# A change to a kernel

A Trainium2 kernel in raw Bass. Each change is traced through the code before it is run; then its result is given, and at the end why.

## The inputs

From the reference program:

~~~python
kernel_name = 'mk_adaln_d2_jaxref_r8_0104d7'
~~~

The reference program's inputs, by name, type and shape:

~~~text
L0_attn_x: float32 [8, 512, 128]
L0_attn_Wqkv: float32 [128, 384]
L0_attn_Wproj: float32 [128, 128]
L0_attn_bproj: float32 [128]
L0_attn_alpha: float32 [16]
L0_attn_beta: float32 [16]
L0_attn_gamma: float32 [16]
L0_attn_A: float32 [4, 16, 16]
L0_attn_Wphi1: float32 [4, 16, 8]
L0_attn_bphi1: float32 [4, 8]
L0_attn_Wphi2: float32 [4, 8, 2]
L0_attn_bphi2: float32 [4, 2]
L0_attn_Wpsi1: float32 [4, 16, 16]
L0_attn_bpsi1: float32 [4, 16]
L0_attn_ln_g: float32 [4, 16]
L0_attn_ln_b: float32 [4, 16]
L0_attn_Wpsi2: float32 [4, 16, 2]
L0_attn_bpsi2: float32 [4, 2]
L0_attn_mixing: float32 [4]
L0_attn_temp_scale: float32 []
L0_ffn_router_kernel_DE: float32 [128, 8]
L0_ffn_kernel_gating_EDF: float32 [8, 128, 256]
L0_ffn_kernel_up_EDF: float32 [8, 128, 256]
L0_ffn_kernel_down_EFD: float32 [8, 256, 128]
L0_c: float32 [8, 128]
L0_wmod: float32 [128, 768]
L1_attn_w_qkv: float32 [384, 128]
L1_attn_w_out: float32 [128, 128]
L1_attn_b_out: float32 [128]
L1_ffn_router_w: float32 [32, 128]
L1_ffn_router_bias: float32 [32]
L1_ffn_gate_w: float32 [32, 128, 128]
L1_ffn_up_w: float32 [32, 128, 128]
L1_ffn_down_w: float32 [32, 128, 128]
L1_ffn_sgate_w: float32 [512, 128]
L1_ffn_sup_w: float32 [512, 128]
L1_ffn_sdown_w: float32 [128, 512]
L1_c: float32 [8, 128]
L1_wmod: float32 [128, 768]
~~~

## The kernel

This version passes the check below. Parts that the changes do not touch are left out, as marked.

~~~python
from contextlib import ExitStack
import concourse.bass as bass
from concourse import mybir
F32 = mybir.dt.float32
F32R = mybir.dt.float32r
U32 = mybir.dt.uint32
ALU = mybir.AluOpType
ACT = mybir.ActivationFunctionType
AX = mybir.AxisListType
P = 128
NH = 16
HD = P // NH
HG = 4
NG = NH // HG
TOK = 512
NT = TOK // P
TEMPERATURE = 0.72
EPS = 1e-5
EXPERTS = [8, 32]
PER_EXPERT = [2, 1]
SHARED = [0, 4]
TOPK = [2, 4]
CHUNKS = [EXPERTS[l] * PER_EXPERT[l] + SHARED[l] for l in range(2)]
SHIFT_ROWS = 2
COPY0 = 8
M_SA, M_CA, M_GA, M_GAB, M_SB, M_CB, M_GB, M_PER = 0, 1, 2, 3, 4, 5, 6, 7
M_VAL = 14
# ... lines 28 to 43 stand in the diff
C_HEAD = 264
C_RQ, C_RK = 280, 296
C_RT = 312
C_BM = 440
C_IOTA = 504
C_SEL = 536
C_COLS = 568
# ... lines 51 to 55 left out
A_Q, A_K, A_V, A_O, A_COLS = 0, 512, 1024, 1152, 1280
def kernel_body(nc, xT, attw, alpha, beta, modw, consts, kaw, ffg, ffu, ffd0, ffg1, ffu1, ffd1,
                                 router0, router1, rbias, outT):
    NB = xT.shape[0]
    ctx = ExitStack()
    with ctx:
        def sb(name, shape, dt=F32):
# ... lines 63 to 75 stand in the diff
        rb = sb("rb", [P, EXPERTS[1]])
        MC = max(CHUNKS)
        whi = sb("whi", [P, 2, MC, P], F32R)
        wlo = sb("wlo", [P, 2, MC, P], F32R)
        wdn = sb("wdn", [P, MC, P])
        modb = sb("modb", [P, NB, M_COLS])
        mbn = sb("mbn", [P, 2])
# ... lines 83 to 86 left out
        msgn = sb("msgn", [P, 2, 2, NB])
        hsum = sb("hsum", [P, NB])
        kd = sb("kd", [P, 2, NB, NH])
        xn = sb("xn", [P, TOK])
        xa = sb("xa", [P, TOK])
        xe = sb("xe", [P, TOK])
        xc = sb("xc", [P, TOK])
        sq = sb("sq", [P, TOK])
# ... lines 95 to 101 stand in the diff
        pr = sb("pr", [P, P_TILES, TOK])
        stage = pr[:, :, :].rearrange("p a c -> p (a c)")
        alph = stage[:, 3 * TOK:4 * TOK]
        kw = xa[:, 0:K_COLS]
        kt = stage[:, 4 * TOK:4 * TOK + 14 * P].rearrange("p (a b) -> p a b", b=P)
        qst = sb("qst", [P, 3, TOK], F32R)
        kst = sb("kst", [P, 2, TOK])
        hit = sb("hit", [P, 2, TOK], F32R)
        kz = sb("kz", [P, KZ_SLOTS, HG, TOK], F32R)
        vx = sb("vx", [P, NT, NH, 32])
        mx = sb("mx", [P, NG, NT, HG])
# ... lines 113 to 122 left out
        r2 = sb("r2", [P, NT])
# ... lines 124 to 128 left out
        wd = sb("wd", [P, NT, P])
        c_in = sem("c_in")
        w_in = sem("w_in")
        g_in = sem("g_in")
# ... lines 133 to 135 left out
        pdve = sem("pdve")
        pact = sem("pact")
        ppe = sem("ppe")
        lmean = sem("lmean")
        lcent = sem("lcent")
        lsq = sem("lsq")
        lvar = sem("lvar")
        llog = sem("llog")
        lrs = sem("lrs")
        lnorm = sem("lnorm")
        lh = sem("lh")
        lsum = sem("lsum")
        scaled = sem("scaled")
        N_CONST = 9
        block = ctx.enter_context(nc.Block())
        PE_MOD, PE_QM, PE_QK, PE_P1, PE_AX, PE_PS, PE_MU, PE_VAR, PE_PH, PE_PSI, PE_KA = range(1, 12)
        ACT_SILU, ACT_ABS, ACT_PH1, ACT_VAR, ACT_RS, ACT_GELU = range(1, 7)
        D_HM, D_KD, D_QK, D_AX, D_PS, D_SQ, D_LNG, D_TERM, D_ALL = (
            PRE["hm"], PRE["kd"], PRE["qk"], PRE["ax"], PRE["psi"], PRE["sq"], PRE["lng"], PRE["term"], PRE["all"])
        def sems(l):
# ... lines 156 to 168 stand in the diff
        def pieces(l):
            return [(m, c0, min(PIECE, CHUNKS[l] - c0)) for m in range(2) for c0 in range(0, CHUNKS[l], PIECE)]
        def split_count(l, n):
            return l * len(pieces(0)) + n
        def staged(n):
            return ebuf[:, n % 4, :]
        srcx = [xT, x1T]
        dstx = [x1T, outT]
        STK = [("k", 0), ("q", 0), ("v", 0)] + [(w, t) for t in range(1, NG) for w in "kq"]
# ... lines 178 to 180 left out
        def at(b, per, k):
            reg, off = b
            return off * per + k if reg is None else reg * per + (off * per + k)
        def index(b):
            reg, off = b
            return off if reg is None else reg + off
        def is_batch(b, k):
            return b[0] is None and b[1] == k
# ... lines 189 to 294 stand in the diff
                    first = n == 0 and kind in ("k_mm", "k_hi", "k_lo", "q_mm", "q_hi", "q_lo", "v_mm", "v_copy")
                    if first or kind in N_KINDS:
                        ln, b = following
                    elif kind in X_KINDS:
                        ln, b = l, experts
                    else:
                        ln, b = l, attention
                    emit(ln, kind, n, b)
            phase(0, None, None, (0, (None, 0)))
            for l in range(2):
                phase(l, (None, 0), None, (l, (None, 1)), True)
                before(l, (None, 1))
                with eng.Fori(1, NB - 1) as i:
                    before(l, (i, 0))
                    phase(l, (i, 0), (i, -1), (l, (i, 1)))
                before(l, (None, NB - 1))
                phase(l, (None, NB - 1), (None, NB - 2), None)
                phase(l, None, (None, NB - 1), (1, (None, 0)) if l == 0 else None)
        @block.sync
        def _(sp):
            sp.dma_start(cst[:, :], consts).then_inc(c_in, 16)
            sp.dma_start(kw, kaw).then_inc(c_in, 16)
            for l in range(2):
                sp.dma_start(stage[:, l * 768:(l + 1) * 768], modw[l]).then_inc(c_in, 16)
            sp.dma_start(aw[:, :], attw[0]).then_inc(c_in, 16)
            sp.dma_start(alph, alpha.partition_broadcast(P)).then_inc(c_in, 16)
            sp.dma_start(bet[:, :], beta.partition_broadcast(P)).then_inc(c_in, 16)
            sp.dma_start(rw[0][:, :], router0).then_inc(c_in, 16)
            sp.dma_start(rw[1][:, :], router1).then_inc(c_in, 16)
            sp.dma_start(rb[:, :], rbias.partition_broadcast(P)).then_inc(w_in, 16)
            sp.dma_start(xn[:, :], xT[0, :, :]).then_inc(px_in, 16)
            with sp.Fori(1, NB) as i:
# ... lines 327 to 332 stand in the diff
                    sp.wait_ge(S[0]["x_out"], at(b, 16, 16))
                    sp.wait_ge(S[0]["cent0"], NB)
                sp.dma_start(xn[:, :], srcx[l][index(b), :, :]).then_inc(S[l]["xn_in"], 16)
            def load_attention(l, b):
                wait(sp, S[l]["xa1"], at(b, 1, 0))
                if l == 1:
                    sp.wait_ge(S[0]["x_out"], at(b, 16, 16))
                    sp.wait_ge(S[0]["xa1"], NB)
                sp.dma_start(xa[:, :], srcx[l][index(b), :, :]).then_inc(S[l]["xa_in"], 16)
# ... lines 342 to 376 stand in the diff
            s0.then_inc(zero_p, 1)
            nc.gpsimd.memset(vx[:, :, :, :], 0.0).then_inc(zero_p, 1)
            pool.wait_ge(zero_p, 2)
# ... lines 380 to 402 stand in the diff
            pe.wait_ge(c_in, 16 * N_CONST)
            pe.wait_ge(pact, ACT_SILU)
            for l in range(2):
                for j in range(6):
                    last = mm(ps[:, 0, (l * 6 + j) * NB:(l * 6 + j + 1) * NB],
                              stage[:, l * 768 + j * P:l * 768 + (j + 1) * P], sc[:, l, :], start=True, stop=True)
            last.then_inc(ppe, 1)
            def moments(i):
                pe.wait_ge(px_in, i * 16 + 16)
                wait(pe, lcent, i)
                mm(ps[:, 6, :], ones, xn[:, :], start=True, stop=True).then_inc(lmean, 1)
                pe.wait_ge(lsq, i + 1)
                wait(pe, llog, i)
                mm(ps[:, 7, :], ones, sq[:, :], start=True, stop=True).then_inc(lvar, 1)
# ... lines 417 to 419 left out
            pe.wait_ge(pdve, D_HM)
# ... lines 421 to 423 left out
            for n, c in enumerate((C_RQ, C_RK)):
                last = mm(ps[0:16, 2, 0:P], cst[:, c:c + 16], kd[:, n, :, :].rearrange("p a b -> p (a b)"),
# ... lines 426 to 443 left out
            misc = [S[0]["cent0"], 0]
            def take(semaphore, value):
                wait(pe, *misc)
                misc[:] = [semaphore, value]
            def emit(l, kind, n, b):
                s = S[l]
                E, NCH = EXPERTS[l], CHUNKS[l]
                EC = E * PER_EXPERT[l]
# ... lines 452 to 460 left out
                elif kind in ("var0", "var1"):
# ... lines 462 to 464 left out
                    mm(m, ones, sq[:, :], start=True, stop=True).then_inc(s["mom" + k], 1)
                elif kind in ("k_mm", "q_mm"):
# ... lines 467 to 471 left out
                    mm(m, aw[:, c:c + P], h[:, :], start=True, stop=True).then_inc(s["stk_mm"], 1)
                elif kind == "v_mm":
                    take(s["stk_r"], at(b, 9, STK.index(("v", 0)) + 1))
                    for q in range(NT):
                        last = mm(m[:, q * P:(q + 1) * P], h[:, q * P:(q + 1) * P], aw[:, A_V:A_V + P],
                                  start=True, stop=True)
                    last.then_inc(s["stk_mm"], 1)
                elif kind == "score":
                    t, q, j = n // GT, n % GT // HG, n % HG
# ... lines 481 to 488 stand in the diff
                    take(s["sh_r"], at(b, 4, n + 1))
                    for q in range(NT):
                        last = nc.tensor.transpose(m[:, q * P:(q + 1) * P], shc[:, q, :], ident)
                    last.then_inc(s["sh_mm"], 1)
                elif kind == "turned":
                    t, k, j = n // GT, n % GT // HG, n % HG
                    if n % GT == 0:
                        pe.wait_ge(s["sh_q"], at(b, 4, t + 1))
                    wait(pe, s["p_r"] if l == 0 else s["y_p"], at(b, NS, n - 1))
                    mm(ps[:, B_ST + n % 2, :], kz[:, t % KZ_SLOTS, j, k * P:(k + 1) * P], qst[:, Q_SLOT[t], :],
                       start=True, stop=True).then_inc(s["st_mm"], 1)
                elif kind == "pv":
                    t, k = n // NT, n % NT
                    pe.wait_ge(s["p_r"], at(b, NS, 4 * n + 4) if l == 0 else at(b, NS // 2, 2 * n + 2))
                    if k == 0:
                        wait(pe, s["o_c"], at(b, 4, t))
                    if n == 0:
                        pe.wait_ge(s["stk_r"], at(b, 9, STK.index(("v", 0)) + 1))
                    for j in range(HG):
                        last = mm(ps[32 * j:32 * j + 32, B_PV, :], vx[:, k, HG * t + j, :],
                                  pr[:, (4 * n + j) % P_TILES, :], start=(k == 0), stop=(k == NT - 1))
                    last.then_inc(s["pv"], 1)
                elif kind == "sums_tr":
                    pe.wait_ge(s["o_c"], at(b, 4, n + 1))
                    take(s["o_n"], at(b, 4, n + 1))
                    for q in range(NT):
                        last = nc.tensor.transpose(m[:, q * P:(q + 1) * P], o[:, q * P:(q + 1) * P], ident)
                    last.then_inc(s["o_tr"], 1)
                elif kind == "a_tr":
                    pe.wait_ge(s["o_n"], at(b, 4, 4))
                    take(s["a_ev"], at(b, 1, 1))
                    for q in range(NT):
                        last = nc.tensor.transpose(m[:, q * P:(q + 1) * P], a[:, q, :], ident)
                    last.then_inc(s["a_tr"], 1)
                elif kind == "proj":
                    take(s["xa1"], at(b, 1, 1))
                    mm(m, aw[:, A_O:A_O + P], o[:, :], start=True, stop=True).then_inc(s["proj"], 1)
                elif kind == "route_mm":
                    pe.wait_ge(s["hr1"], at(b, 1, 1))
                    take(s["rt_d"], at(b, RT_N[l], 1))
                    for q in range(NT):
                        last = mm(m[:, q * E:(q + 1) * E], h1[:, q * P:(q + 1) * P], rw[l][:, :],
                                  start=True, stop=True)
                    last.then_inc(s["rt_mm"], 1)
                elif kind == "w_tr":
                    pe.wait_ge(s["w_c"], at(b, 1, 1))
                    take(s["w_r"], at(b, 1, 1))
                    for q in range(NT):
                        last = nc.tensor.transpose(m[:, q * P:(q + 1) * P], wd[:, q, :], ident)
                    last.then_inc(s["w_tr"], 1)
                elif kind in ("gate", "up"):
                    g = kind == "gate"
# ... lines 541 to 556 stand in the diff
                    mm(bank, whi[:, w, n, :], hhi[:, :], start=False, stop=True).then_inc(s["g_mm" if g else "u_mm"], 1)
                elif kind == "down":
                    pe.wait_ge(s["h_r"], at(b, NCH, n + 1))
                    mm(ps[:, B_ACC, :], wdn[:, n, :], hid[:, n % 2, :], start=(n == 0), stop=(n == NCH - 1))\
                        .then_inc(s["dn"], 1)
            def before(l, b):
                misc[:] = [S[l]["xa1"], at(b, 1, 0)]
                if is_batch(b, 1):
                    pe.wait_ge(wsp, split_count(l, len(pieces(l))))
                    pe.wait_ge(wspd, split_count(l, len(pieces(l))))
                    pe.wait_ge(g_in, 16 * (l + 1))
            pe.wait_ge(pdve, D_ALL)
            phases(pe, emit, before)
        @block.scalar
        def _(act):
            act.preload_act_table_set("silu_and_others")
# ... lines 573 to 576 left out
            for g in range(2):
                last = nc.scalar.activation(mabs[:, :, g, :],
                                            ps[:, 0, 0:12 * NB].rearrange("p (a b c) -> p a b c", a=2, b=6)[
                                                :, :, 2 + 3 * g, :], ACT.Abs)
            last.then_inc(pact, 1)
# ... lines 582 to 599 left out
            def emit(l, kind, n, b):
                s = S[l]
                E, NCH = EXPERTS[l], CHUNKS[l]
# ... lines 603 to 647 left out
                elif kind == "a_copy":
# ... lines 649 to 653 left out
                    else:
                        nc.scalar.activation(o[:, :], m, ACT.Copy).then_inc(s["a_ev"], 1)
                elif kind == "split":
                    w, c0, k = pieces(l)[n]
                    act.wait_ge(wstg[n % 4], 16 * (split_count(l, n) // 4) + 16)
                    nc.scalar.activation(whi[:, w, c0:c0 + k, :].rearrange("p a b -> p (a b)"), staged(n),
                                         ACT.Copy).then_inc(wsp, 1)
                elif kind == "h_hi":
                    act.wait_ge(s["norm1"], at(b, 1, 1))
                    act.wait_ge(s["mbxr"], at(b, 1, 1))
                    o0 = l * M_PER + M_SB
                    nc.scalar.activation(hhi[:, :], xc[:, :], ACT.Identity, scale=mbx[:, o0 + 1:o0 + 2],
                                         bias=mbx[:, o0:o0 + 1]).then_inc(s["hhir"], 1)
                elif kind == "route_exp" or (kind == "route_exp2" and l == 0):
                    act.wait_ge(s["rt_d"], at(b, RT_N[l], RT_EXP if kind == "route_exp" else RT_EXP2))
# ... lines 669 to 684 stand in the diff
                        nc.scalar.activation(v, v, ACT.Exp, scale=-1.0).then_inc(s["sil_r"], 1)
            act.wait_ge(pdve, D_ALL)
            phases(act, emit, lambda l, b: None)
        @block.vector
        def _(dve):
            ve = nc.vector
            count = [0]
            def link(ins, name=None):
                count[0] += 1
                ins.then_inc(pdve, 1)
                dve.wait_ge(pdve, count[0])
# ... lines 696 to 702 stand in the diff
            dve.wait_ge(pact, ACT_ABS)
            for l in range(2):
                mp = ps[:, 0, l * 6 * NB:(l + 1) * 6 * NB].rearrange("p (a b) -> p b a", a=6)
                for g in range(2):
                    o0 = l * M_PER + (M_SA if g == 0 else M_SB)
                    link(ve.tensor_copy(modb[:, :, o0], mp[:, :, 3 * g]))
                    link(ve.tensor_scalar(modb[:, :, o0 + 1], mp[:, :, 3 * g + 1], 1.0, None, ALU.add))
# ... lines 710 to 716 left out
            def normed(i):
                dve.wait_ge(lmean, i + 1)
                wait(dve, lh, 2 * i)
                ve.tensor_tensor(xc[:, :], xn[:, :], ps[:, 6, :], ALU.subtract).then_inc(lcent, 1)
# ... lines 721 to 734 left out
            link(ve.tensor_scalar(hsum[:, :], hsum[:, :], 1.0 / TOK, None, ALU.mult), "hm")
# ... lines 736 to 742 left out
            link(ve.tensor_copy(kt[0:16, 0, :], ps[0:16, 2, 0:P]), "qk")
            dve.wait_ge(ppe, PE_AX)
            link(ve.tensor_copy(kt[0:64, 1, :], ps[0:64, 4, 0:P]), "ax")
            dve.wait_ge(ppe, PE_PS)
            link(ve.tensor_scalar(kt[0:64, 2, :], ps[0:64, 5, 0:P], kw[0:64, K_BS1:K_BS1 + 1], None, ALU.add), "psi")
            dve.wait_ge(ppe, PE_MU)
            link(ve.tensor_tensor(kt[0:64, 3, :], kt[0:64, 2, :], ps[0:64, 4, 0:P], ALU.subtract))
            link(ve.tensor_tensor(kt[0:64, 4, :], kt[0:64, 3, :], kt[0:64, 3, :], ALU.mult), "sq")
# ... lines 751 to 771 left out
            def emit(l, kind, n, b):
                s = S[l]
                E, NCH = EXPERTS[l], CHUNKS[l]
                EC = E * PER_EXPERT[l]
                m = ps[:, B_MISC, :]
                def bc(t):
                    return t.unsqueeze(2).to_broadcast([P, NT, E])
                le, ee, re, me = lg[:, :, 0:E], ex[:, :, 0:E], rsc[:, :, 0:E], msk[:, :, 0:E]
                K = TOPK[l]
# ... lines 781 to 809 left out
                    ve.tensor_tensor(hlo[:, :], h1, hhi[:, :].bitcast(F32), ALU.subtract).then_inc(s["hlor"], 1)
                elif kind == "k_lo":
                    p = STK_K[n]
                    dve.wait_ge(s["stk_t"], at(b, 8, SPLITS.index(p) + 1))
                    wait(dve, s["kzr"], at(b, 16, 4 * n - 4))
                    ve.scalar_tensor_tensor(out=kst[:, n % 2, :], in0=m, scalar=cst[:, C_ONE2:C_ONE2 + 1],
                                            in1=hit[:, 0, :].bitcast(F32), op0=ALU.add, op1=ALU.subtract)\
                        .then_inc(s["stk_r"], 1)
                elif kind == "q_lo":
                    p = STK_Q[n]
                    dve.wait_ge(s["stk_t"], at(b, 8, SPLITS.index(p) + 1))
                    wait(dve, s["st_mm"], at(b, NS, GT if n == NG - 1 else 0))
                    ve.tensor_tensor(qst[:, Q_SLOT[n], :], m, hit[:, 1, :].bitcast(F32), ALU.subtract)\
                        .then_inc(s["stk_r"], 1)
                elif kind == "v_copy":
                    dve.wait_ge(s["stk_mm"], at(b, 9, STK.index(("v", 0)) + 1))
                    wait(dve, s["pv"], at(b, 16, 0))
                    ve.tensor_copy(vx[:, :, :, 0:HD], m.rearrange("p (a b c) -> p a b c", a=NT, b=NH))\
                        .then_inc(s["stk_r"], 1)
# ... lines 829 to 835 stand in the diff
                        bg = bet[:, HG * t:HG * t + HG].unsqueeze(1).to_broadcast([P, NT, HG])
                        if l == 0:
                            ve.tensor_tensor(mxb[:, :, :], mx[:, t, :, :], bg, ALU.add).then_inc(s["sh_b"], 1)
                        else:
                            ve.tensor_scalar(mxb[:, :, :], mx[:, t, :, :], 1.0, None, ALU.add).then_inc(s["sh_b"], 1)
                        dve.wait_ge(s["sh_b"], at(b, 4, t + 1))
                        wait(dve, s["sh_mm"], at(b, 4, t))
                        for r in range(SHIFT_ROWS):
                            if l == 0:
                                last = ve.tensor_tensor(cols[:, :, :, r], bg, mxb[:, :, :], ALU.subtract)
                            else:
                                last = ve.tensor_scalar(cols[:, :, :, r], mxb[:, :, :], -1.0, None, ALU.mult)
                        last.then_inc(s["sh_c"], 1)
                elif kind == "shift_lo":
                    dve.wait_ge(s["sh_t"], at(b, 4, n + 1))
                    ve.tensor_tensor(shr[:, :], m, shr[:, :].bitcast(F32), ALU.subtract).then_inc(s["sh_r"], 1)
                elif kind == "cubic":
                    dve.wait_ge(s["sq_p"], at(b, NS, n + 1))
# ... lines 854 to 879 left out
                elif kind == "split":
                    w, c0, k = pieces(l)[n]
# ... lines 882 to 900 left out
                elif kind == "route3":
                    dve.nop(nofuse=True)
                    for q in range(NT):
                        last = ve.max(top[:, q, :], rsc[:, q, 0:E])
                    rt(s, l, b, 7, last)
                    dve.nop(nofuse=True)
                    for q in range(NT):
                        last = ve.max_index(topi[:, q, :], top[:, q, :], rsc[:, q, 0:E])
                    rt(s, l, b, 8, last)
                    rt(s, l, b, 9, ve.tensor_copy(topf[:, :, :], topi[:, :, :]))
                elif kind == "route4":
                    iota = cst[:, C_IOTA:C_IOTA + E]
                    for q in range(NT):
                        last = ve.tensor_tensor(eq[:, q, 0:E, 0:K], iota.unsqueeze(2).to_broadcast([P, E, K]),
# ... lines 915 to 921 left out
                elif kind == "route5":
                    if l == 0:
                        dve.wait_ge(s["rt_e"], at(b, 2, 2))
                        rt(s, l, b, 13, ve.tensor_tensor(re, ee, me, ALU.mult))
                    rt(s, l, b, 14 - l, ve.tensor_reduce(r1[:, :], re, AX.X, ALU.add))
                    if l == 0:
                        rt(s, l, b, 15, ve.tensor_scalar(r1[:, :], r1[:, :], 2.0, None, ALU.mult))
# ... lines 929 to 959 stand in the diff
                    ve.scalar_tensor_tensor(out=xe[:, :], in0=ps[:, B_ACC, :], scalar=mbx[:, g0:g0 + 1],
                                            in1=xe[:, :], op0=ALU.mult, op1=ALU.add).then_inc(s["xf"], 1)
            phases(dve, emit, lambda l, b: None)
# ... lines 963 to 969 stand in the diff
    z["xT"] = x.transpose(0, 2, 1)
    def stack(w):
        s = np.zeros((P, NG, HG, 32), np.float32)
        v = w.reshape(P, NG, HG, HD)
        for r in range(3):
            s[:, :, :, COPY0 + HD * r:COPY0 + HD * (r + 1)] = v
# ... lines 976 to 1058 left out
~~~

## The check

Each version is built for the chip and then run in the instruction-level simulator with its race detector on. The run must end, and the outputs must be finite and agree with the reference within bounds. A version can fail by a data race, a semaphore race, a deadlock, NaN or inf, wrong values, a read of memory that it has not written, or a refusal by the build. The simulator fills memory that was never written with NaN and refuses most reads of bytes that still belong to an earlier tile.

## Change 1, to the kernel above

~~~diff
--- before.py
+++ after.py
@@ -28,16 +28,66 @@
 M_COLS = 16
 GT = NT * HG
 NS = NG * GT
-TLAG = GT + 6
-PV_LAG = [2, 3]
+TLAG = [22, 22]
+PV_LAG = [2, 4]
+AFTER = [1, 1]
 P_TILES = 8
 KZ_SLOTS = 3
 Q_SLOT = [0, 1, 2, 0]
 CHUNK_STEP = [4, 2]
-CHUNK0 = 16
-LAST_SLOT = 97
+CHUNK0 = [18, 18]
+LAGS = [{"spread": 0, "gate": 0, "silu": 1, "weigh": 1, "up": 2, "hidden": 3, "down": 5},
+        {"spread": 0, "gate": 0, "silu": 1, "weigh": 1, "up": 2, "hidden": 3, "down": 4}]
+HEAD = [{"mean1": 0,
+         "centre1": 1,
+         "var1": 4,
+         "rstd1": 5,
+         "norm1": 6,
+         "h_hi": 7,
+         "h_lo": 8,
+         "route_mm": 10,
+         "route1": 11,
+         "route_exp": 12,
+         "route2": 12,
+         "route3": 13,
+         "route4": 14,
+         "route_exp2": 15,
+         "route5": 15,
+         "w_tr": 16,
+         "w_hi": 17},
+        {"mean1": 0,
+         "centre1": 1,
+         "var1": 4,
+         "rstd1": 5,
+         "norm1": 6,
+         "h_hi": 7,
+         "h_lo": 8,
+         "route_mm": 10,
+         "route1": 11,
+         "route_exp": 12,
+         "route2": 12,
+         "route3": 13,
+         "route4": 14,
+         "route_exp2": 15,
+         "route5": 15,
+         "w_tr": 16,
+         "w_hi": 17}]
+NEXT = [{"mean0": 68, "centre0": 69, "var0": 72, "rstd0": 73, "norm0": 75},
+        {"mean0": 68, "centre0": 69, "var0": 72, "rstd0": 73, "norm0": 75}]
+ORDER = [["load_attention", "load_next", "k_hi", "q_hi", "shift_hi", "sums", "a_copy", "w_hi", "cubic",
+          "score", "turned", "recip", "split", "hidden", "silu", "weigh", "gate", "up", "down", "pv",
+          "k_lo", "q_lo", "shift_lo", "heads", "v_copy", "centre0", "centre1", "rstd0", "norm0", "rstd1",
+          "norm1", "h_hi", "h_lo", "route1", "route_exp", "route2", "route3", "route4", "route_exp2",
+          "route5", "result", "add", "spread", "k_mm", "q_mm", "v_mm", "shift_tr", "sums_tr", "a_tr",
+          "proj", "mean0", "var0", "mean1", "var1", "route_mm", "w_tr"],
+         ["load_attention", "load_next", "k_hi", "q_hi", "shift_hi", "sums", "a_copy", "w_hi", "cubic",
+          "score", "turned", "recip", "split", "hidden", "silu", "weigh", "gate", "up", "down", "pv",
+          "k_lo", "q_lo", "shift_lo", "heads", "v_copy", "centre0", "centre1", "rstd0", "norm0", "rstd1",
+          "norm1", "h_hi", "h_lo", "route1", "route_exp", "route2", "route3", "route4", "route_exp2",
+          "route5", "result", "add", "spread", "k_mm", "q_mm", "v_mm", "shift_tr", "sums_tr", "a_tr",
+          "proj", "mean0", "var0", "mean1", "var1", "route_mm", "w_tr"]]
 X_KINDS = ("mean1", "centre1", "var1", "rstd1", "norm1", "h_hi", "h_lo", "route_mm", "route1", "route2", "route3",
-           "route4", "route5", "route_exp", "route_exp2", "w_tr", "w_hi", "w_lo", "gate", "silu", "up", "hidden",
+           "route4", "route5", "route_exp", "route_exp2", "w_tr", "w_hi", "spread", "gate", "silu", "weigh", "up", "hidden",
            "down", "result")
 C_ID, C_ONES = 0, 128
 C_LOQ, C_LOK, C_LOS, C_LOW, C_ONE2 = 256, 257, 258, 259, 260
@@ -63,13 +113,15 @@
             return ctx.enter_context(nc.sbuf_tensor(name, shape, dt))
         def sem(name):
             return ctx.enter_context(nc.semaphore(name))
+        w_rows = nc.dram_tensor("w_rows", [2, NB, max(EXPERTS), TOK], F32, kind="Internal").ap()
         x1T = nc.dram_tensor("x1T", [NB, P, TOK], F32, kind="Internal").ap()
         ps = ctx.enter_context(nc.psum_tensor("ps", [P, 8, TOK], F32))
-        B_S, B_ST, B_PV, B_MISC, B_G, B_U, B_ACC = 0, 1, 3, 4, 5, 6, 7
+        B_S = [[0, 1], [0]]
+        B_ST, B_PV, B_MISC, B_ACC = 2, 4, 5, 7
+        B_G, B_U = [6, 1], [6, 6]
         cst = sb("cst", [P, C_COLS])
         ident = cst[:, C_ID:C_ID + P]
         ones = cst[:, C_ONES:C_ONES + P]
-        selr = sb("selr", [P, 32], F32R)
         aw = sb("aw", [P, A_COLS])
         bet = sb("bet", [P, NH])
         rw = [sb(f"rw{l}", [P, EXPERTS[l]]) for l in range(2)]
@@ -95,7 +147,8 @@
         h = sb("h", [P, TOK])
         hhi = sb("hhi", [P, TOK], F32R)
         hlo = sb("hlo", [P, TOK], F32R)
-        wst = sb("wst", [P, TOK], F32R)
+        wt = sb("wt", [32, TOK])
+        wbr = sb("wbr", [P, 2, TOK])
         ebuf = sb("ebuf", [P, 4, TOK])
         sil, hid = ebuf[:, 0:2, :], ebuf[:, 2:4, :]
         h1 = ebuf[:, 3, :]
@@ -156,13 +209,14 @@
             names = ("xn_in xa_in x_out mbnr mbar mbxr mom0 cent0 sqd0 logv0 rstd0 norm0 hr0 "
                      "mom1 cent1 sqd1 logv1 rstd1 norm1 hr1 stk_mm stk_t stk_r kzr s_mm s_red "
                      "sh_b sh_c sh_mm sh_t sh_r sh_q st_mm p_r pv o_c o_tr o_rc o_n a_tr a_ev proj xa1 xa2 "
-                     "hhir hlor rt_mm rt_d rt_e w_c w_tr w_t w_r wb g_mm u_mm sil_r a_r t_r h_r dn xf").split()
+                     "hhir hlor rt_mm rt_d rt_e w_c w_tr w_r w_out g_mm u_mm sil_r a_r t_r h_r dn xf").split()
             if l == 1:
                 names += ["sq_p", "y_p", "ln_p", "e_r", "l_r"]
             return {n: sem(f"{n}{l}") for n in names}
         S = [sems(0), sems(1)]
         wsp = sem("wsp")
         wspd = sem("wspd")
+        wb_in = [sem(f"wb_in{n}") for n in range(2)]
         wstg = [sem(f"wstg{n}") for n in range(4)]
         ffw = [(ffg, ffu, ffd0), (ffg1, ffu1, ffd1)]
         PIECE = 4
@@ -189,106 +243,55 @@
         def wait(eng, semaphore, value):
             if not isinstance(value, int) or value > 0:
                 eng.wait_ge(semaphore, value)
+        def stacked(t, w, slot):
+            return [(slot, w + "_mm", t), (slot + 1, w + "_hi", t), (slot + 1, w + "_lo", t)]
         def slots(l, attention, experts, following, weights):
             EC, NCH, STEP = EXPERTS[l] * PER_EXPERT[l], CHUNKS[l], CHUNK_STEP[l]
-            for g in range(LAST_SLOT + 1):
-                chunk = {lag: (g - CHUNK0 - lag) // STEP for lag in range(4)
-                         if experts and g >= CHUNK0 + lag and (g - CHUNK0 - lag) % STEP == 0
-                         and (g - CHUNK0 - lag) // STEP < NCH}
-                u = g - TLAG
-                if attention:
-                    for t in range(NG):
-                        if t >= 1 and g == GT * t - 9:
-                            yield "k_hi", t
-                        if t >= 1 and g == GT * t - 7:
-                            yield "q_hi", t
-                        if g == GT * t + 19:
-                            yield "shift_hi", t
-                        if g == GT * t + 40 + l:
-                            yield "sums", t
-                    if g == 95:
-                        yield "a_copy", 0
-                if following and g in (87, 89):
-                    yield "k_hi" if g == 87 else "q_hi", 0
-                if experts and g == 17:
-                    yield "w_hi", 0
-                if attention:
-                    if l == 1 and 1 <= u <= NS:
-                        yield "cubic", u - 1
-                    if g < NS:
-                        yield "score", g
-                    if 0 <= u < NS:
-                        yield "turned", u
-                    if l == 1 and u >= 3 and u % 2 and (u - 3) // 2 < NS // 2:
-                        yield "recip", (u - 3) // 2
-                if weights and g >= 3 and (g - 3) % 4 == 0 and (g - 3) // 4 < len(pieces(l)):
-                    yield "split", (g - 3) // 4
-                if 2 in chunk:
-                    yield "hidden", chunk[2]
-                if 3 in chunk:
-                    yield "down", chunk[3]
-                if 1 in chunk:
-                    yield "silu", chunk[1]
-                if 0 in chunk:
-                    yield "gate", chunk[0]
-                v = u - 5 - l
-                if attention and v >= 0 and v % 4 == 0 and v // 4 < NG * NT:
-                    yield "pv", v // 4
-                if attention:
-                    for t in range(NG):
-                        if t >= 1 and g == GT * t - 9:
-                            yield "k_lo", t
-                        if t >= 1 and g == GT * t - 7:
-                            yield "q_lo", t
-                        if g == GT * t + 19:
-                            yield "shift_lo", t
-                        if g == GT * t + 43:
-                            yield "heads", t
-                if following:
-                    if g == 69:
-                        yield "centre0", 0
-                    if g == 73:
-                        yield "rstd0", 0
-                    if g == 75:
-                        yield "norm0", 0
-                    if g in (87, 89):
-                        yield "k_lo" if g == 87 else "q_lo", 0
-                    if g == 93:
-                        yield "v_copy", 0
-                if experts:
-                    for slot, kind in ((1, "centre1"), (5, "rstd1"), (6, "norm1"), (7, "h_hi"), (8, "h_lo"),
-                                       (11, "route1"), (12, "route_exp"), (12, "route2"), (13, "route3"),
-                                       (14, "route4"), (15, "route_exp2"), (15, "route5"), (17, "w_lo"),
-                                       (CHUNK0 + STEP * (NCH - 1) + 5, "result")):
-                        if g == slot:
-                            yield kind, 0
-                if attention and g == 97:
-                    yield "add", 0
-                if attention:
-                    for t in range(NG):
-                        if t >= 1 and g == GT * t - 10:
-                            yield "k_mm", t
-                        if t >= 1 and g == GT * t - 8:
-                            yield "q_mm", t
-                        if g == GT * t + 18:
-                            yield "shift_tr", t
-                        if g == GT * t + 42:
-                            yield "sums_tr", t
-                    if g == 94:
-                        yield "a_tr", 0
-                    if g == 96:
-                        yield "proj", 0
-                if following:
-                    for slot, kind in ((68, "mean0"), (72, "var0"), (86, "k_mm"), (88, "q_mm"), (92, "v_mm")):
-                        if g == slot:
-                            yield kind, 0
-                if experts:
-                    for slot, kind in ((0, "mean1"), (4, "var1"), (10, "route_mm"), (16, "w_tr")):
-                        if g == slot:
-                            yield kind, 0
-                if 1 in chunk:
-                    yield "up", chunk[1]
-        N_KINDS = ("mean0", "centre0", "var0", "rstd0", "norm0")
+            pv0 = TLAG[l] + PV_LAG[l] + HG - 1
+            end = AFTER[l] + pv0 + 4 * (NG * NT - 1)
+            once = []
+            if attention:
+                once += [(0, "load_attention", 0)]
+                for t in range(NG):
+                    if t >= 1:
+                        once += stacked(t, "k", GT * t - 10) + stacked(t, "q", GT * t - 8)
+                    once += [(GT * t + 18, "shift_tr", t), (GT * t + 19, "shift_hi", t), (GT * t + 19, "shift_lo", t)]
+                    s = pv0 + GT * t + 4 * (NT - 1) + AFTER[l]
+                    s2 = s + (s + 1) % 2 + 1
+                    once += [(s, "sums", t), (s2, "sums_tr", t), (s2 + 1, "heads", t)]
+                e = end + end % 2 + 4
+                once += [(e, "a_tr", 0), (e + 1, "a_copy", 0), (e + 2, "proj", 0), (e + 3, "add", 0)]
+            if following:
+                k0 = TLAG[l] + NS
+                once += [(40 if attention or experts else 0, "load_next", 0)]
+                once += [(slot, kind, 0) for kind, slot in NEXT[l].items()]
+                once += stacked(0, "k", k0) + stacked(0, "q", k0 + 2) + [(end + end % 2 + 8, "v_mm", 0), (end + end % 2 + 9, "v_copy", 0)]
+            if experts:
+                once += [(slot, kind, 0) for kind, slot in HEAD[l].items()]
+                once += [
+                         (CHUNK0[l] + STEP * (NCH - 1) + LAGS[l]["down"] + 2, "result", 0)]
+                for c in range(NCH):
+                    for kind, lag in LAGS[l].items():
+                        if kind == "spread":
+                            if c < EC and c % PER_EXPERT[l] == 0:
+                                once += [(CHUNK0[l] + STEP * c + lag, kind, c // PER_EXPERT[l])]
+                        elif kind != "weigh" or c < EC:
+                            once += [(CHUNK0[l] + STEP * c + lag, kind, c)]
+            if attention:
+                for n in range(NS):
+                    once += [(n, "score", n), (TLAG[l] + n, "turned", n)]
+                    if l == 1:
+                        once += [(TLAG[l] + n + 1, "cubic", n)]
+                        if n % 2:
+                            once += [(TLAG[l] + n + 2, "recip", n // 2)]
+                for n in range(NG * NT):
+                    once += [(pv0 + 4 * n, "pv", n)]
+            if weights:
+                once += [(3 + 4 * n, "split", n) for n in range(len(pieces(l)))]
+            once.sort(key=lambda e: (e[0], ORDER[l].index(e[1]), e[2]))
+            for _, kind, n in once:
+                yield kind, n
+        N_KINDS = ("load_next", "mean0", "centre0", "var0", "rstd0", "norm0")
         def phases(eng, emit, before):
             def phase(l, attention, experts, following, weights=False):
                 for kind, n in slots(l, attention, experts, following, weights):
@@ -327,6 +330,14 @@
                 sp.wait_ge(lcent, i)
                 sp.dma_start(xn[:, :], xT[i, :, :]).then_inc(px_in, 16)
             sp.wait_ge(lcent, NB)
+            def route(l, b):
+                sp.wait_ge(S[l]["w_r"], at(b, 1, 1))
+                sp.dma_start(w_rows[l, index(b), 0:EXPERTS[l], :], wt[0:EXPERTS[l], :]).then_inc(S[l]["w_out"], 16)
+                sp.wait_ge(S[l]["w_out"], at(b, 16, 16))
+            def spread(l, b, e):
+                if e >= 2:
+                    sp.wait_ge(S[l]["t_r"], at(b, EXPERTS[l] * PER_EXPERT[l], (e - 1) * PER_EXPERT[l]))
+                sp.dma_start(wbr[:, e % 2, :], w_rows[l, index(b), e, :].partition_broadcast(P))                    .then_inc(wb_in[e % 2], 16)
             def load_next(l, b):
                 wait(sp, S[l]["cent0"], at(b, 1, 0))
                 if l == 1:
@@ -342,35 +353,36 @@
             def store(l, b):
                 sp.wait_ge(S[l]["xf"], at(b, 1, 1))
                 sp.dma_start(dstx[l][index(b), :, :], xe[:, :]).then_inc(S[l]["x_out"], 16)
-            load_next(0, (None, 0))
-            for l in range(2):
-                s = S[l]
-                if l == 0:
-                    sp.wait_ge(pdve, D_ALL)
-                load_attention(l, (None, 0))
-                load_next(l, (None, 1))
-                if l == 1:
-                    sp.wait_ge(S[0]["dn"], NB * CHUNKS[0])
-                    sp.wait_ge(S[0]["h_r"], NB * CHUNKS[0])
-                for n, (m, c0, k) in enumerate(pieces(l)):
+            def emit(l, kind, n, b):
+                if kind == "load_next":
+                    load_next(l, b)
+                elif kind == "load_attention":
+                    if l == 0 and is_batch(b, 0):
+                        sp.wait_ge(pdve, D_ALL)
+                    load_attention(l, b)
+                elif kind == "w_hi":
+                    route(l, b)
+                elif kind == "spread":
+                    spread(l, b, n)
+                elif kind == "result":
+                    store(l, b)
+                elif kind == "split":
+                    if n == 0:
+                        if l == 1:
+                            sp.wait_ge(S[0]["dn"], NB * CHUNKS[0])
+                            sp.wait_ge(S[0]["h_r"], NB * CHUNKS[0])
+                        sp.dma_start(wdn[:, 0:CHUNKS[l], :].rearrange("p a b -> p (a b)"), ffw[l][2])                            .then_inc(g_in, 16)
+                    w, c0, k = pieces(l)[n]
                     if n >= 4:
                         sp.wait_ge(wsp, split_count(l, n - 3))
                         sp.wait_ge(wspd, split_count(l, n - 3))
-                    sp.dma_start(staged(n), ffw[l][m][:, c0 * P:(c0 + k) * P]).then_inc(wstg[n % 4], 16)
-                    if n == 3:
-                        sp.dma_start(wdn[:, 0:CHUNKS[l], :].rearrange("p a b -> p (a b)"), ffw[l][2]).then_inc(g_in, 16)
-                with sp.Fori(1, NB - 1) as i:
-                    load_attention(l, (i, 0))
-                    load_next(l, (i, 1))
-                    store(l, (i, -1))
-                load_attention(l, (None, NB - 1))
-                store(l, (None, NB - 2))
-                if l == 0:
-                    sp.wait_ge(s["proj"], NB)
+                    sp.dma_start(staged(n), ffw[l][w][:, c0 * P:(c0 + k) * P]).then_inc(wstg[n % 4], 16)
+                elif kind == "add" and l == 0 and is_batch(b, NB - 1):
+                    sp.wait_ge(S[0]["proj"], NB)
                     sp.dma_start(aw[:, :], attw[1]).then_inc(w_in, 16)
-                    load_next(1, (None, 0))
-                store(l, (None, NB - 1))
-                sp.wait_ge(s["x_out"], NB * 16)
+            phases(sp, emit, lambda l, b: None)
+            for l in range(2):
+                sp.wait_ge(S[l]["x_out"], NB * 16)
         @block.gpsimd
         def _(pool):
             s0 = nc.gpsimd.memset(kz[:, :, :, :].bitcast(F32).rearrange("p a b c -> p (a b c)"), 0.0)
@@ -380,23 +392,43 @@
             nc.gpsimd.memset(vx[:, :, :, HD:HD + 1], 1.0).then_inc(ones_set, 1)
             nc.gpsimd.memset(shc[:, :, :], 0.0).then_inc(ones_set, 1)
             nc.gpsimd.memset(wd[:, :, :], 0.0).then_inc(ones_set, 1)
+            full = [None, 0]
+            quad = [None, 0]
+            def after(last):
+                if last[0] is not None:
+                    pool.wait_ge(*last)
+                    last[0] = None
             def emit(l, kind, n, b):
                 s = S[l]
                 if kind == "k_lo":
-                    wait(pool, s["sh_q"], at(b, 4, max(n - 1, 0)))
+                    after(full)
                     pool.wait_ge(s["stk_r"], at(b, 9, STK_K[n] + 1))
                     wait(pool, s["st_mm"], at(b, NS, GT if n == KZ_SLOTS else 0))
                     pool.nop(nofuse=True)
                     for j in range(HG):
                         q = slice(32 * j, 32 * j + 32)
                         nc.gpsimd.tensor_copy(kz[q, n % KZ_SLOTS, j, :], kst[q, n % 2, :]).then_inc(s["kzr"], 1)
+                    quad[:] = [s["kzr"], at(b, 16, 4 * n + 4)]
                 elif kind == "shift_lo":
-                    pool.wait_ge(s["kzr"], at(b, 16, 4 * min(n + 2, NG)))
+                    after(quad)
                     pool.wait_ge(s["sh_r"], at(b, 4, n + 1))
                     q = Q_SLOT[n]
                     nc.gpsimd.tensor_tensor(qst[:, q, :], qst[:, q, :].bitcast(F32), shr[:, :].bitcast(F32),
                                             ALU.add).then_inc(s["sh_q"], 1)
-            phases(pool, emit, lambda l, b: None)
+                    full[:] = [s["sh_q"], at(b, 4, n + 1)]
+                elif kind == "weigh":
+                    EC = EXPERTS[l] * PER_EXPERT[l]
+                    after(quad)
+                    pool.wait_ge(s["a_r"], at(b, CHUNKS[l], n + 1))
+                    e = n // PER_EXPERT[l]
+                    pool.wait_ge(wb_in[e % 2], at(b, 8 * EXPERTS[l], 8 * NB * EXPERTS[0] * l + 16 * (e // 2) + 16))
+                    v = sil[:, n % 2, :]
+                    nc.gpsimd.tensor_tensor(v, v, wbr[:, e % 2, :], ALU.mult).then_inc(s["t_r"], 1)
+                    full[:] = [s["t_r"], at(b, EC, n + 1)]
+            def before(l, b):
+                full[0] = None
+                quad[:] = [S[l]["kzr"], at(b, 16, 4)]
+            phases(pool, emit, before)
         @block.tensor
         def _(pe):
             mm = nc.tensor.matmul
@@ -481,8 +513,8 @@
                     if n % GT == 0:
                         pe.wait_ge(s["kzr"], at(b, 16, 4 * t + 4))
                         pe.wait_ge(s["stk_r"], at(b, 9, STK_Q[t] + 1))
-                    wait(pe, s["s_red"], at(b, NS, n))
-                    mm(ps[:, B_S, :], qst[:, Q_SLOT[t], q * P:(q + 1) * P], kz[:, t % KZ_SLOTS, j, :],
+                    wait(pe, s["s_red"], at(b, NS, n + 1 - len(B_S[l])))
+                    mm(ps[:, B_S[l][n % len(B_S[l])], :], qst[:, Q_SLOT[t], q * P:(q + 1) * P], kz[:, t % KZ_SLOTS, j, :],
                        start=True, stop=True).then_inc(s["s_mm"], 1)
                 elif kind == "shift_tr":
                     pe.wait_ge(s["sh_c"], at(b, 4, n + 1))
@@ -541,16 +573,11 @@
                     if g and n == 0:
                         pe.wait_ge(s["hhir"], at(b, 1, 1))
                         pe.wait_ge(s["hlor"], at(b, 1, 1))
-                    if not g and n < EC:
-                        if n == 0:
-                            pe.wait_ge(s["w_r"], at(b, 1, 1))
-                        take(s["t_r"], at(b, EC, n + 1))
-                        e = n // PER_EXPERT[l]
-                        mm(m, selr[:, e:e + 1].to_broadcast([P, P]), wst[:, :], start=True, stop=True)\
-                            .then_inc(s["wb"], 1)
-                    if n >= 1:
-                        pe.wait_ge(s["a_r" if g else "h_r"], at(b, NCH, n))
-                    bank = ps[:, B_G if g else B_U, :]
+                    if l == 0 and not g:
+                        pe.wait_ge(s["a_r"], at(b, NCH, n + 1))
+                    elif n >= 1:
+                        pe.wait_ge(s["a_r" if l == 1 and g else "h_r"], at(b, NCH, n))
+                    bank = ps[:, B_G[l] if g else B_U[l], :]
                     w = 0 if g else 1
                     mm(bank, wlo[:, w, n, :], hhi[:, :], start=True, stop=False)
                     mm(bank, whi[:, w, n, :], hlo[:, :], start=False, stop=False)
@@ -669,16 +696,16 @@
                     nc.scalar.activation(ex[:, :, 0:E], lg[:, :, 0:E], ACT.Exp).then_inc(s["rt_e"], 1)
                 elif kind == "w_hi":
                     act.wait_ge(s["w_tr"], at(b, 1, 1))
-                    nc.scalar.activation(wst[:, :], m, ACT.Copy, scale=cst[:, C_LOW:C_LOW + 1]).then_inc(s["w_t"], 1)
+                    nc.scalar.activation(wt[:, :], m[0:32, :], ACT.Copy).then_inc(s["w_r"], 1)
                 elif kind == "gate":
                     act.wait_ge(s["g_mm"], at(b, NCH, n + 1))
                     if n >= 2:
                         act.wait_ge(s["h_r"], at(b, NCH, n - 1))
                     v = sil[:, n % 2, :]
                     if l == 0:
-                        nc.scalar.activation(v, ps[:, B_G, :], ACT.Tanh, scale=0.5).then_inc(s["sil_r"], 1)
+                        nc.scalar.activation(v, ps[:, B_G[l], :], ACT.Tanh, scale=0.5).then_inc(s["sil_r"], 1)
                     else:
-                        nc.scalar.activation(v, ps[:, B_G, :], ACT.Exp, scale=-1.0).then_inc(s["e_r"], 1)
+                        nc.scalar.activation(v, ps[:, B_G[l], :], ACT.Exp, scale=-1.0).then_inc(s["e_r"], 1)
                         act.wait_ge(s["e_r"], at(b, NCH, n + 1))
                         nc.scalar.activation(v, v, ACT.Ln, bias=1.0).then_inc(s["l_r"], 1)
                         act.wait_ge(s["l_r"], at(b, NCH, n + 1))
@@ -696,7 +723,6 @@
                 if name:
                     assert PRE[name] == count[0], (name, count[0])
             dve.wait_ge(c_in, 16 * N_CONST)
-            link(ve.tensor_copy(selr[:, :], cst[:, C_SEL:C_SEL + 32]))
             link(ve.scalar_tensor_tensor(out=aw[:, A_Q:A_Q + 512], in0=aw[:, A_Q:A_Q + 512],
                                          scalar=float(HD) ** -0.5 / TEMPERATURE, in1=alph,
                                          op0=ALU.mult, op1=ALU.mult))
@@ -829,7 +855,7 @@
                 elif kind == "score":
                     t, q, j = n // GT, n % GT // HG, n % HG
                     dve.wait_ge(s["s_mm"], at(b, NS, n + 1))
-                    ve.tensor_reduce(mx[:, t, q, j:j + 1], ps[:, B_S, :], AX.X, ALU.max).then_inc(s["s_red"], 1)
+                    ve.tensor_reduce(mx[:, t, q, j:j + 1], ps[:, B_S[l][n % len(B_S[l])], :], AX.X, ALU.max).then_inc(s["s_red"], 1)
                     if n % GT == GT - 1:
                         dve.wait_ge(s["s_red"], at(b, NS, n + 1))
                         cols = shc[:, :, :].rearrange("p a (j r) -> p a j r", r=32)[:, :, :, 0:SHIFT_ROWS]
@@ -929,31 +955,25 @@
                     else:
                         rt(s, l, b, 14, ve.tensor_scalar(r1[:, :], r1[:, :], 1e-12, None, ALU.max))
                     rt(s, l, b, RT_N[l], ve.reciprocal(r2[:, :], r1[:, :]))
-                    for r in range(2):
-                        last = ve.tensor_tensor(wd[:, :, 32 * r:32 * r + E], re, bc(r2[:, :]), ALU.mult)
-                    last.then_inc(s["w_c"], 1)
-                elif kind == "w_lo":
-                    dve.wait_ge(s["w_t"], at(b, 1, 1))
-                    ve.tensor_tensor(wst[:, :], m, wst[:, :].bitcast(F32), ALU.subtract).then_inc(s["w_r"], 1)
+                    ve.tensor_tensor(wd[:, :, 0:E], re, bc(r2[:, :]), ALU.mult).then_inc(s["w_c"], 1)
                 elif kind == "silu":
                     dve.wait_ge(s["sil_r"], at(b, NCH, n + 1))
                     v = sil[:, n % 2, :]
                     if l == 0:
-                        ve.scalar_tensor_tensor(out=v, in0=v, scalar=1.0, in1=ps[:, B_G, :], op0=ALU.add,
+                        ve.scalar_tensor_tensor(out=v, in0=v, scalar=1.0, in1=ps[:, B_G[l], :], op0=ALU.add,
                                                 op1=ALU.mult).then_inc(s["a_r"], 1)
                     else:
-                        ve.tensor_tensor(v, v, ps[:, B_G, :], ALU.mult).then_inc(s["a_r"], 1)
+                        ve.tensor_tensor(v, v, ps[:, B_G[l], :], ALU.mult).then_inc(s["a_r"], 1)
                 elif kind == "hidden":
                     v = sil[:, n % 2, :]
-                    dve.wait_ge(s["a_r"], at(b, NCH, n + 1))
                     if n < EC:
-                        dve.wait_ge(s["wb"], at(b, EC, n + 1))
-                        ve.tensor_tensor(v, v, m, ALU.mult).then_inc(s["t_r"], 1)
                         dve.wait_ge(s["t_r"], at(b, EC, n + 1))
+                    else:
+                        dve.wait_ge(s["a_r"], at(b, NCH, n + 1))
                     dve.wait_ge(s["u_mm"], at(b, NCH, n + 1))
                     if n >= 2:
                         dve.wait_ge(s["dn"], at(b, NCH, n - 1))
-                    ve.tensor_tensor(hid[:, n % 2, :], v, ps[:, B_U, :], ALU.mult).then_inc(s["h_r"], 1)
+                    ve.tensor_tensor(hid[:, n % 2, :], v, ps[:, B_U[l], :], ALU.mult).then_inc(s["h_r"], 1)
                 elif kind == "result":
                     dve.wait_ge(s["dn"], at(b, NCH, NCH))
                     g0 = l * M_PER + M_GB
@@ -963,7 +983,7 @@
 RT_N = [16, 15]
 RT_EXP = 3
 RT_EXP2 = 12
-PRE = {"hm": 25, "kd": 27, "qk": 28, "ax": 29, "psi": 30, "sq": 32, "lng": 34, "term": 37, "all": 40}
+PRE = {"hm": 24, "kd": 26, "qk": 27, "ax": 28, "psi": 29, "sq": 31, "lng": 33, "term": 36, "all": 39}
 def layouts(np, d):
     z = {}
     x = d["L0_attn_x"]
~~~

### Trace

1. Hunks in order.
- Tables: `TLAG`, `PV_LAG`, `CHUNK0`, `LAGS`, `HEAD`, `NEXT`, `ORDER` replace hard-coded slots, and `X_KINDS` gains spread and weigh.
- Buffers: `w_rows` in DRAM, `wt`, `wbr`. `selr` and `wst` go. PSUM banks: `B_S` [0,1]/[0], ST 2-3, PV 4, MISC 5, G 6/1, U 6/6, ACC 7.
- Semaphores: `w_t` and `wb` go; `w_out` and `wb_in[2]` come.
- `slots` is rewritten as a sorted list.
- Sync engine: route, spread, and emit through `phases`.
- GpSimd: `after`, `weigh`, `before`.
- Tensor: score banks, up without its MISC matmul, new gate/up waits.
- Scalar: `w_hi` writes `wt`. Vector: `w_lo` is gone and `hidden` waits `t_r`. `PRE` drops by one.

2. `PRE`: one `link` (the `selr` copy, before "hm") is removed and every entry falls by one, 25 to 24 through 40 to 39. It agrees.

3. New slots for layer 0: pv0 = 22+2+4-1 = 27, end = 1+27+4*15 = 88, e = 92. So a_tr 92, a_copy 93, proj 94, add 95, v_mm 88+0+8 = 96, v_copy 97. Result is 18+4*15+5+2 = 85. Layer 1: pv0 = 29, end = 90, a_tr 94, proj 96, add 97, v_mm 98, v_copy 99, result 94. Before the change v_mm was 92, v_copy 93, proj 96 and add 97. The relative order of proj and v_mm has therefore reversed.

4. Layer-0 bank 6 is shared by gate and up. Does up(0) overwrite the gate before silu reads it? `pe.wait_ge(s["a_r"], at(b, NCH, n + 1))` holds up(0) until silu(0), and gate(1) waits `h_r` >= 1. Closed. In layer 1 gate is bank 1, waiting `a_r` >= n, and up is bank 6, waiting `h_r` >= n. Layer-1 scores use bank 0 alone and wait `s_red` >= n. Layer-0 scores alternate and wait `s_red` >= n-1, which frees the bank used two trips before.

5. `wt`: the scalar engine rewrites it for the next batch with no wait on `w_out`. Is the earlier row store complete? The queue for spread(0) stands behind `sp.wait_ge(S[l]["w_out"], at(b, 16, 16))`; weigh waits `wb_in`, hidden waits `t_r`, and next-batch route5 follows hidden on Vector, then w_c, w_tr, w_hi. That chain orders it. Who fills rows 0 to 31? `m[0:32, :]` is the result of full transposes of `wd`, zeroed by `nc.gpsimd.memset(wd...)`, so unused rows are zeros.

6. `wbr`: spread(2) waits `t_r` >= 1*PER_EXPERT, so expert 0 is finished: 2 in layer 0. A middle one, e=5, waits 8. The last, e=7, waits 12. `wb_in` per slot rises 8*E per batch (layer 0: 64 = 4*16), and layer 1 starts from 8*NB*8. The counts match. The wait for an even expert cannot be met by the odd one, since the semaphores are separate. Both operands of weigh are SBUF, legal for GpSimd.

7. GpSimd `full` and `quad`: k_lo sets `quad`, and shift_lo or weigh waits on it once; either sets `full`, which the next k_lo waits on. In a phase after `before`, `quad` is `kzr` at 16b+4, which k_lo(0) of the previous phase already produces. No self-wait appears.

8. Sync order: load_attention 0, w_hi 17, spread 18.., load_next 40, result 85, add 95. load_next(i+1) waits cent0 >= i+1, made in the preceding phase. Spread waits concern chunks already scheduled earlier. The `aw` reload waits `proj` >= NB in a phase whose following is None, so no v_mm remains. No cycle is seen. Layer-1 staging waits `dn` and `h_r` of all layer-0 chunks, freeing ebuf and `wdn`.

9. MISC bank under the reversed order. PE keeps one release record: `take` waits for the old one, then stores the new. At slot 94 proj records `xa1` at (b,1,1). At slot 96 v_mm runs `take(s["stk_r"], at(b, 9, STK.index(("v", 0)) + 1))`: it waits `xa1`, writes four blocks of bank 5, and records `stk_r` >= 9b+3 for the following batch. No later MISC user stands in the phase, so that record is still pending at its end.

10. Then `before` runs `misc[:] = [S[l]["xa1"], at(b, 1, 0)]`. The pending `stk_r` record is dropped and replaced by `xa1` >= b, a count already seen by v_mm. First trip: phase (None,0) of layer 0 ends with v_mm for batch 1 and record `stk_r` >= 12; `before(0,(None,1))` writes `xa1` >= 1. A middle trip i drops `stk_r` >= 9i+3 in favour of `xa1` >= i.

11. Does anything else put v_copy ahead of the next bank-5 write? Slot 0 on PE holds score(0), then mean1 (`HEAD` 0). Score(0) waits `kzr` 16b+4 and `stk_r` >= at(b,9,STK_Q[0]+1). `STK` begins k0, q0, v0, so if `STK_Q` holds indices into it (its line is left out, but its uses with `SPLITS.index(p)` fit), that is 9b+2, one short of v. The `is_batch(b, 1)` waits `wsp`, `wspd`, `g_in` concern splits, whose last slot is 31 or 71. pv waits for v, but at slot 27 or 29.

12. mean1's own body is left out. It needs the add result; add is emitted at slot 95 on Vector, before v_copy at 97, so a wait on `xa1` or `xa2` does not cover v_copy. The printed var1 writes `m`, and the record `misc = [S[0]["cent0"], 0]` shows the moments pass through the same bank. PE is free to issue score(0) and mean1 while Vector executes `ve.tensor_copy(vx[:, :, :, 0:HD], m.rearrange(...))`, a read of bank 5. The Trainium skill's PSUM page states that the hardware does not arbitrate a TensorE write against a VectorE read in one bank and quadrant; it is a collision.

13. The opening following-only phase escapes: no `before` comes between it and phase (None,0), so its record survives. The hazard arises at every later boundary with both attention and following.

14. Weighing: banks, row broadcast, staging and pool waits close. The open place is v_copy's read of MISC against mean1's write, unordered once `before` overwrites the record. The hidden mean1 lines could add a wait, but one on `stk_r` of v was not needed under the old order. The race detector is expected to report it before any value comparison; wrong values are second.

Verdict before the run: it fails with a data race (chance of passing: 12 in 100).

### Result

The version failed with a data race.

~~~text
PsumBankConflict: PSUM bank conflict (core 0): DVE READ(ps) and the earlier PE WRITE(ps) both use PSUM bank 5, partitions 0-31, and nothing orders them: the earlier instruction is PE instruction #293 and engine DVE is only synchronized with PE instructions through #291.
Prior Instruction I-2180 :  PE Matmult wait:S[xa10]>=R[PE_PE_phases_fori_2157_i_snap_2160] out=[dt.float32@ps_set+2560:[[4096, 128], [1, 512]]] in=[dt.float32@xe_set:[[512, 128], [1, 512]], dt.float32@cst_set+128:[[568, 128], [1, 128]]] start_tensor_calc=True stop_tensor_calc=True tile_size=(128, 128) tile_position=(0, 0)  update:S[mom10]++1
Current Instruction I-10106 : DVE TensorCopy wait:S[pv0]>=16 out=[dt.float32@vx_set:[[2048, 128], [32, 64], [1, 8]]] in=[dt.float32@ps_set+2560:[[4096, 128], [1, 512]]]  update:S[stk_r0]++1
~~~

## Trying a fix

Steps 9 to 11 found this. PE #293 is the `mom10` matmul into bank 5, with the printed wait on `xa10`; DVE's `stk_r0` TensorCopy is `v_copy`, synchronized through #291. `before` must carry v_mm's `stk_r` record, because `v_mm` now ends the phase.

~~~diff
--- before.py
+++ after.py
@@ -588,5 +588,5 @@
                         .then_inc(s["dn"], 1)
             def before(l, b):
-                misc[:] = [S[l]["xa1"], at(b, 1, 0)]
+                misc[:] = [S[l]["stk_r"], at(b, 9, STK.index(("v", 0)) + 1)]
                 if is_batch(b, 1):
                     pe.wait_ge(wsp, split_count(l, len(pieces(l))))
~~~

Each `before(l, b)` follows a phase whose `v_mm` served that same b, so mean1 now waits for exactly that `v_copy`, at 9b+3. Vector finishes it without needing mean1, so no cycle appears, and `v_mm` already waited for `xa1`. Later `stk_r` increments come from Vector after the counted ones. The remaining risk is a second fault, hidden so far, in the row-spread DMAs, the weighing waits or a left-out line. Chance of passing: 77 in 100.

The patched version passed the check.

The pass confirms that the reset in `before` was the fault; the patched version was not run on a chip. The patch cures it and adds no more order than needed: mean1 may write bank 5 only after `v_copy` has read it. It gives up only the overlap of that read with mean1 and the PE work queued behind it. The new slots, banks and row spread all stay, and no printed line shows another place to mend.

## Why change 1 failed

A release record has to name the reader of the last write to the shared bank, or something ordered after that read, unless another wait already orders the next write behind it. That rule comes from `take` and `before`. Before the change v_mm stood at 92; a_tr at 94 waited on its `stk_r` record, and proj at 96 left `xa1` as the last one, so the reset lost nothing.

On a chip the colliding reader mostly gets wrong data, as the Trainium skill's PSUM page states. Even without overlap, mean1 landing first destroys V. A chip would be harmed (not run).

The trace in hindsight. Steps 9, 10 and 12 decided it, and they hold: v_mm as last user, the dropped `stk_r` record, and add ahead of v_copy.

Step 11 leaned on the left-out `STK_Q` line and step 12 on mean1's left-out body. The message settles the latter: the matmul writes bank 5 and waits on S[xa10]. Step 14's wrong values would share this cause and were not seen, since the race was reported first; the patched version removes it. Its pass also agrees with the closings of steps 4 to 8 in the simulator.

To carry over. When a rescheduling moves the last user of a shared PSUM bank, check every hard-coded "last release" reset at a phase boundary against the new last user's reader.
